# Finer interleaving of table-tile evacuation with one-hot placement: sixteen digits per group, larger scatter batches, and an earlier block-column computation

A Trainium2 kernel in raw Bass, reviewed for correctness before it was run.

## The reference

~~~python
import numpy as np
import jax
import jax.numpy as jnp
def _softmax(x, axis=-1):
    return jax.nn.softmax(x, axis=axis)
def _gelu(x):
    return jax.nn.gelu(x, approximate=True)
def _silu(x):
    return jax.nn.silu(x)
def _sigmoid(x):
    return jax.nn.sigmoid(x)
def _layernorm(x, axis=-1, eps=1e-05):
    m = jnp.mean(x, axis=axis, keepdims=True)
    v = jnp.var(x, axis=axis, keepdims=True)
    return (x - m) / jnp.sqrt(v + eps)
def _scatter_add(tgt, idx, src, axis=0):
    return tgt.at[idx].add(src)
def _segment_sum(src, seg, n):
    return jax.ops.segment_sum(src, seg, n)
kernel_name = 'mk_gnn_resnorm_d1_gnn_r32_069fb0'
def setup_inputs(seed: int=0):
    np.random.seed(seed)
    _w = jnp.asarray
    def _rec_inputs():
        import jax
        import jax.numpy as jnp
        _gk = jax.random.key(seed)
        x = -0.0003713 + 1 * jax.random.normal(jax.random.fold_in(_gk, 1), (3125, 128), jnp.float32)
        src = jax.random.randint(jax.random.fold_in(_gk, 2), (50000,), 0, 3125, jnp.int32)
        dst = jnp.minimum((3125 * jax.random.uniform(jax.random.fold_in(_gk, 3), (50000,)) ** 2.0).astype(jnp.int32), 99999)
        _o = jnp.argsort(dst, stable=True)
        src = src[_o]
        dst = dst[_o]
        edge_type_16 = jax.random.randint(jax.random.fold_in(_gk, 12), (50000,), 0, 16, jnp.int32)
        return (x, src, dst, edge_type_16)
    x, src, dst, edge_type_16 = _rec_inputs()
    def _L0_gnn_setup():
        import jax, jax.numpy as jnp
        import numpy as np
        N_NODES = 3125
        N_EDGES = 18750
        D_IN = 128
        D_OUT = 128
        N_REL = 16
        N_BASES = 8
        key = jax.random.key(seed)
        ks = jax.random.split(key, 6)
        x = jax.random.normal(ks[0], (N_NODES, D_IN), dtype=jnp.float32)
        edge_index = jax.random.randint(ks[1], (2, N_EDGES), 0, N_NODES, dtype=jnp.int64)
        edge_type = jax.random.randint(ks[2], (N_EDGES,), 0, N_REL, dtype=jnp.int64)
        b_lim = float(np.sqrt(6.0 / (D_IN + D_OUT)))
        c_lim = float(np.sqrt(6.0 / (N_REL + N_BASES)))
        w_lim = float(np.sqrt(6.0 / (D_IN + D_OUT)))
        bases = jax.random.uniform(ks[3], (N_BASES, D_IN, D_OUT), jnp.float32, -b_lim, b_lim)
        coefficients = jax.random.uniform(ks[4], (N_REL, N_BASES), jnp.float32, -c_lim, c_lim)
        w_self = jax.random.uniform(ks[5], (D_OUT, D_IN), jnp.float32, -w_lim, w_lim)
        return {'x': x, 'edge_index': edge_index, 'edge_type': edge_type, 'bases': bases, 'coefficients': coefficients, 'w_self': w_self}
    _L0_gnn_all = _L0_gnn_setup()
    _L0_gnn_in = {k: v for k, v in _L0_gnn_all.items() if k in ('bases', 'coefficients', 'w_self')}
    del _L0_gnn_all
    return {'x': x, 'src': src, 'dst': dst, 'edge_type_16': edge_type_16, 'L0_gnn_bases': _L0_gnn_in['bases'], 'L0_gnn_coefficients': _L0_gnn_in['coefficients'], 'L0_gnn_w_self': _L0_gnn_in['w_self']}
def reference(x, src, dst, edge_type_16, L0_gnn_bases, L0_gnn_coefficients, L0_gnn_w_self):
    import jax
    import jax.numpy as jnp
    def _L0_gnn_ref(x, edge_index, edge_type, bases, coefficients, w_self):
        import jax, jax.numpy as jnp
        import numpy as np
        N_NODES = 3125
        N_EDGES = 18750
        D_IN = 128
        D_OUT = 128
        N_REL = 16
        N_BASES = 8
        out = x @ w_self.T
        weights = jnp.einsum('rb,bio->rio', coefficients, bases)
        row, col = (edge_index[0], edge_index[1])
        xc = x[col]
        n_rel = weights.shape[0]
        msg = jnp.zeros((xc.shape[0], w_self.shape[0]), dtype=x.dtype)
        for r in range(n_rel):
            sel = (edge_type == r)[:, None]
            msg = msg + jnp.where(sel, xc @ weights[r], jnp.zeros((), x.dtype))
        out = out.at[row].add(msg)
        return out
    edge_index = jnp.stack([src, dst])
    x = _layernorm(x + _L0_gnn_ref(x, edge_index, edge_type_16, L0_gnn_bases, L0_gnn_coefficients, L0_gnn_w_self), axis=-1)
    return x
_drawn_inputs = setup_inputs
def setup_inputs(seed=0):
    import zlib
    import numpy as np
    out = dict(_drawn_inputs(seed))
    spreads = {}
    factors = {}
    for name, (base, spread) in spreads.items():
        noise = np.random.default_rng([zlib.crc32(name.encode()), seed]).standard_normal(out[name].shape)
        drawn = base * np.exp(spread * noise) if base else spread * noise
        out[name] = jnp.asarray(drawn.astype(out[name].dtype))
    for name, factor in factors.items():
        out[name] = (out[name] * factor).astype(out[name].dtype)
    return out
~~~

## The kernel before

This version passed the check below.

~~~python
from contextlib import ExitStack
import concourse.bass as bass
from concourse import mybir
F32 = mybir.dt.float32
F16 = mybir.dt.float16
BF16 = mybir.dt.bfloat16
I32 = mybir.dt.int32
ALU = mybir.AluOpType
ACT = mybir.ActivationFunctionType
AX_X = mybir.AxisListType.X
P = 128
NODES = 3125
D = 128
TYPES = 16
BASES = 8
EDGES = 50000
EPS = 1e-5
NB = -(-NODES // P)
NFULL = NODES // P
NLAST = NODES - NFULL * P
BLOCK = 256
BLOCKS = -(-NODES // BLOCK)
EP = 125
EJ = EDGES // EP
TILES = (EDGES + BLOCKS * (P - 1)) // P
TP = TILES + TILES % 2
BANK = 512
YCOLS = TYPES * D
YC = YCOLS // BANK
SHIFT = NODES * TYPES * BLOCK // 2
DIGIT = 4096
RY = 4
RP = 15
DVE_DIGITS = (1, 4, 7, 10, 13)
ACT_DIGITS = [v for v in range(RP) if v not in DVE_DIGITS]
EARLY = 9
PLACED = (NB - EARLY) * RP
SU = 8
SCATTER_ROUNDS = (EJ - PLACED) // (2 * SU)
assert SCATTER_ROUNDS * 2 * SU == EJ - PLACED
GU = 8
RG = 2 * GU
IC = P // BASES
IH = D // IC
def rgcn(nc, x, src, dst, etype, bases, coefs, w_self, out):
    ctx = ExitStack()
    with ctx:
        def sb(name, shape, dt):
            return ctx.enter_context(nc.sbuf_tensor(name, shape, dt))
        def sem(name):
            return ctx.enter_context(nc.semaphore(name))
        weights = nc.dram_tensor("weights", (TYPES, D, D), F32).ap()
        table = nc.dram_tensor("table", (NODES * TYPES, D), F32).ap()
        slots = nc.dram_tensor("slots", (P * TP, 1), F32).ap()
        x_sb = sb("x_sb", [P, NB, D], F32)
        xT = sb("xT", [P, NB, P], F32)
        bases_sb = sb("bases_sb", [P, IH, D], F32)
        coef_bc = sb("coef_bc", [P, TYPES, BASES], F32)
        own_i = sb("own_i", [P, BASES], I32)
        own_s = sb("own_s", [P, BASES], I32)
        own = sb("own", [P, BASES], F32)
        same_i = sb("same_i", [P, IC], I32)
        same_m = sb("same_m", [P, IC], I32)
        same = sb("same", [P, IC], F32)
        coef_own = sb("coef_own", [P, TYPES, BASES], F32)
        coef_col = sb("coef_col", [P, TYPES], F32)
        mix = sb("mix", [P, TYPES, IC], F32)
        xcur = sb("xcur", [P, 2, P], F32)
        wself = sb("wself", [P, D], F32)
        wselfT = sb("wselfT", [P, D], F32)
        W = sb("W", [P, TYPES, D], F32)
        ytile = sb("ytile", [P, RY, YCOLS], F32)
        wmix = ytile[:, RY - 1, :].rearrange("p (a c) -> p a c", a=2)
        diag = sb("diag", [P, P], F32)
        ident = sb("ident", [P, P], F32)
        before = sb("before", [P, P], F32)
        ones = sb("ones", [P, P], F32)
        ones_row = sb("ones_row", [P, EJ], F32)
        zeros = sb("zeros", [P, TP], F32)
        iota_slot = sb("iota_slot", [P, P], F16)
        iota_tile = sb("iota_tile", [P, TP], F16)
        iota_row = sb("iota_row", [P, BLOCK], F32)
        iota_t1 = sb("iota_t1", [1, TP], F32)
        src_i = sb("src_i", [EP, EJ], I32)
        dst_i = sb("dst_i", [EP, EJ], I32)
        type_i = sb("type_i", [EP, EJ], I32)
        blk_i = sb("blk_i", [EP, EJ], I32)
        blk_h = sb("blk_h", [EP, EJ], BF16)
        row_i = sb("row_i", [EP, EJ], I32)
        inblk = sb("inblk", [EP, BLOCKS, EJ], BF16)
        rank_all = sb("rank", [P, BLOCKS, EJ], F32)
        rank = rank_all[0:EP, :, :]
        offs = sb("offs", [EP, BLOCKS], F32)
        need_i = sb("need_i", [P, BLOCKS], I32)
        need_t = sb("need_t", [P, BLOCKS], I32)
        need_f = sb("need_f", [P, BLOCKS], F32)
        ends = sb("ends", [P, BLOCKS], F32)
        starts = sb("starts", [P, BLOCKS], F32)
        pos_f = sb("pos_f", [EP, EJ], F32)
        pos_i = sb("pos_i", [EP, EJ], I32)
        tile_i = sb("tile_i", [EP, EJ], I32)
        slot_i = sb("slot_i", [EP, EJ], I32)
        tile_f = sb("tile_f", [EP, EJ], F32)
        slot_f = sb("slot_f", [EP, EJ], F32)
        addr_i = sb("addr_i", [EP, EJ], I32)
        word0 = sb("word0", [EP, EJ], F32)
        word1 = sb("word1", [EP, EJ], F32)
        word = sb("word", [EP, EJ], F32)
        wdig_i = sb("wdig_i", [EP, EJ], I32)
        hi_i = sb("hi_i", [EP, EJ], I32)
        lo_i = sb("lo_i", [EP, EJ], I32)
        hi_f = sb("hi_f", [EP, EJ], F32)
        lo_f = sb("lo_f", [EP, EJ], F32)
        tblk_a = sb("tblk_a", [1, TP], F32)
        tblk_b = sb("tblk_b", [1, TP], F32)
        tblk_i = sb("tblk_i", [1, TP], I32)
        ends_i = sb("ends_i", [1, BLOCKS], I32)
        dst_w = sb("dst_w", [EP, EJ], F32)
        type_w = sb("type_w", [EP, EJ], F32)
        row_w = sb("row_w", [EP, EJ], F32)
        word_pos = sb("word_pos", [EP, EJ], F32)
        zeros_h = sb("zeros_h", [P, TP], F16)
        oneslot = sb("oneslot", [EP, RP, P], F16)
        slotoh = sb("slotoh", [EP, RP, 2, P], F16)
        tileoh = sb("tileoh", [EP, RP, TP], F16)
        sD = sb("sD", [P, TP], F32)
        sw0 = sb("sw0", [P, TP], F32)
        sw = sb("sw", [P, TP], F32)
        sneg = sb("sneg", [P, TP], F32)
        sval = sb("sval", [P, TP], I32)
        sidx = sb("sidx", [P, TP], I32)
        srow_i = sb("srow_i", [P, TP], I32)
        sempty = sb("sempty", [P, TP], F32)
        srow = sb("srow", [P, TP], F32)
        gath = sb("gath", [P, 2, GU, D], F32)
        idx_ring = sb("idx_ring", [P, 2, GU], I32)
        addr_ring = sb("addr_ring", [EP, 2, SU], I32)
        word_ring = sb("word_ring", [EP, 2, SU], F32)
        rowoh = rank_all[:, :, :].rearrange("p k j -> p (k j)")[:, 0:RG * BLOCK].rearrange("p (t r) -> p t r", t=RG)
        in_ytile = ytile[:, :, :].rearrange("p s c -> p (s c)")
        h = in_ytile[:, 0:NB * D].rearrange("p (q f) -> p q f", q=NB)
        normal = in_ytile[:, NB * D:2 * NB * D].rearrange("p (q f) -> p q f", q=NB)
        sq = sb("sq", [P, 4, D], F32)
        hsum = sb("hsum", [P, NB], F32)
        hneg = sb("hneg", [P, NB], F32)
        hvar = sb("hvar", [P, NB], F32)
        hstd = sb("hstd", [P, NB], F32)
        hinv = sb("hinv", [P, NB], F32)
        eps_c = sb("eps_c", [P, 1], F32)
        ps = ctx.enter_context(nc.psum_tensor("ps", [P, 8, BANK], F32))
        acc = ps[:, 0:7, :].rearrange("p b c -> p (b c)")
        ps_hi, ps_lo = ps[:, 4, 0:TP], ps[:, 5, 0:TP]
        ps_before, ps_total = ps[0:EP, 7, 0:BLOCKS], ps[:, 7, BLOCKS:2 * BLOCKS]
        x_loaded = sem("x_loaded")
        bases_loaded = sem("bases_loaded")
        coef_loaded = sem("coef_loaded")
        wself_loaded = sem("wself_loaded")
        src_loaded = sem("src_loaded")
        dst_loaded = sem("dst_loaded")
        consts = sem("consts")
        dve_step = sem("dve_step")
        zero_ready = sem("zero_ready")
        slots_zeroed = sem("slots_zeroed")
        masks = sem("masks")
        xT_made = sem("xT_made")
        xT_copied = sem("xT_copied")
        mix_ready = sem("mix_ready")
        wmix_made = sem("wmix_made")
        wmix_copied = sem("wmix_copied")
        w_stored = [sem(f"w_stored{i}") for i in range(2)]
        w_ready = [sem(f"w_ready{i}") for i in range(2)]
        xcur_ready = sem("xcur_ready")
        rows_ready = sem("rows_ready")
        word_step = sem("word_step")
        word_ready = sem("word_ready")
        digits_ready = sem("digits_ready")
        onehots_ready = sem("onehots_ready")
        ends_ready = sem("ends_ready")
        y_made = sem("y_made")
        y_copied = sem("y_copied")
        y_stored = [sem(f"y_stored{i}") for i in range(RY)]
        ranks_ready = sem("ranks_ready")
        prefix_ready = sem("prefix_ready")
        addr_ready = sem("addr_ready")
        scattered = [sem(f"scattered{i}") for i in range(2)]
        addr_copied = sem("addr_copied")
        idx_copied = sem("idx_copied")
        place_ready = sem("place_ready")
        place_used = sem("place_used")
        slots_loaded = sem("slots_loaded")
        tblk_ready = sem("tblk_ready")
        gathered = [sem(f"gathered{i}") for i in range(RG)]
        rowoh_ready = sem("rowoh_ready")
        summed = sem("summed")
        act_step = sem("act_step")
        std_ready = sem("std_ready")
        normed = sem("normed")
        out_stored = sem("out_stored")
        block = ctx.enter_context(nc.Block())
        CONSTS = 7
        def edge_pieces():
            return [(0, 112), (112, 124), (124, EP)]
        @block.sync
        def _(sp):
            def load_edges(tile, a, s):
                v = a.rearrange("(p j) -> p j", p=EP)
                for lo, hi in edge_pieces():
                    sp.dma_start(tile[lo:hi, :], v[lo:hi, :]).then_inc(s, 16)
            load_edges(src_i, src, src_loaded)
            load_edges(dst_i, dst, dst_loaded)
            load_edges(type_i, etype, dst_loaded)
            sp.wait_ge(zero_ready, 1)
            sp.dma_start(slots.rearrange("(p t) o -> p (t o)", p=P), zeros[:, :]).then_inc(slots_zeroed, 16)
            rows = weights.rearrange("r (i h) o -> (r i) (h o)", h=IH)
            for half in range(2):
                sp.wait_ge(wmix_copied, 2 * (half + 1))
                sp.dma_start(rows[half * P:(half + 1) * P, :], wmix[:, half, :]).then_inc(w_stored[half], 16)
            for half in range(2):
                types = slice(half * TYPES // 2, (half + 1) * TYPES // 2)
                sp.wait_ge(w_stored[half], 16)
                sp.dma_start(W[:, types, :], weights[types, :, :].rearrange("r i o -> i r o")).then_inc(w_ready[half], 16)
            rows = table.rearrange("(n t) o -> n (t o)", t=TYPES)
            with sp.Fori(0, NFULL // RY) as g:
                for s in range(RY):
                    q = g * RY + s
                    sp.wait_ge(y_copied, YC * (q + 1))
                    sp.dma_start(rows[bass.ds(q * P, P), :], ytile[:, s, :]).then_inc(y_stored[s], 16)
            sp.wait_ge(y_copied, YC * NB)
            sp.dma_start(rows[NFULL * P:NODES, :], ytile[0:NLAST, NFULL % RY, :]).then_inc(y_stored[NFULL % RY], 16)
            for half in range(2):
                sp.wait_ge(scattered[half], 16 * SU * SCATTER_ROUNDS)
            sp.dma_start(sD[:, :], slots.rearrange("(p t) o -> p (t o)", p=P)).then_inc(slots_loaded, 16)
            rows = out[0:NFULL * P, :].rearrange("(q p) f -> p q f", p=P)
            for part in range(2):
                tiles = slice(part * NFULL // 2, (part + 1) * NFULL // 2)
                sp.wait_ge(normed, part + 1)
                sp.dma_start(rows[:, tiles, :], normal[:, tiles, :]).then_inc(out_stored, 16)
            sp.wait_ge(normed, 3)
            sp.dma_start(out[NFULL * P:NODES, :], normal[0:NLAST, NFULL, :]).then_inc(out_stored, 16)
            sp.wait_ge(out_stored, 48)
        @block.gpsimd
        def _(pool):
            nc.gpsimd.iota(own_i[:, :], [[-IC, BASES]], channel_multiplier=1).then_inc(consts, 1)
            nc.gpsimd.iota(same_i[:, :], [[-1, IC]], channel_multiplier=1).then_inc(consts, 1)
            nc.gpsimd.iota(diag[:, :], [[1, P]], channel_multiplier=-1,
                           allow_small_or_imprecise_dtypes=True).then_inc(consts, 1)
            nc.gpsimd.iota(iota_slot[:, :], [[1, P]], channel_multiplier=0,
                           allow_small_or_imprecise_dtypes=True).then_inc(consts, 1)
            nc.gpsimd.iota(iota_tile[:, :], [[1, TP]], channel_multiplier=0,
                           allow_small_or_imprecise_dtypes=True).then_inc(consts, 1)
            nc.gpsimd.iota(iota_row[:, :], [[1, BLOCK]], channel_multiplier=0,
                           allow_small_or_imprecise_dtypes=True).then_inc(consts, 1)
            nc.gpsimd.iota(iota_t1[:, :], [[1, TP]], channel_multiplier=0,
                           allow_small_or_imprecise_dtypes=True).then_inc(consts, 1)
            words = [0]
            def wstep(ins):
                words[0] += 1
                ins.then_inc(word_step, 1)
                pool.wait_ge(word_step, words[0])
            pool.wait_ge(dst_loaded, 32 * len(edge_pieces()))
            nc.gpsimd.tensor_scalar(dst_w[:, :], dst_i[:, :], float(TYPES * BLOCK), float(-SHIFT), ALU.mult, ALU.add)
            wstep(nc.gpsimd.tensor_scalar(type_w[:, :], type_i[:, :], float(BLOCK), 0.0, ALU.mult, ALU.add))
            wstep(nc.gpsimd.tensor_tensor(word0[:, :], dst_w[:, :], type_w[:, :], ALU.add))
            pool.wait_ge(rows_ready, 1)
            wstep(nc.gpsimd.tensor_copy(row_w[:, :], row_i[:, :]))
            wstep(nc.gpsimd.tensor_tensor(word1[:, :], word0[:, :], row_w[:, :], ALU.add))
            wstep(nc.gpsimd.tensor_scalar(word_pos[:, :], word1[:, :], 0.0, None, ALU.is_ge))
            nc.gpsimd.tensor_tensor(word[:, :], word1[:, :], word_pos[:, :], ALU.add).then_inc(word_ready, 1)
            pool.wait_ge(word_ready, 1)
            pool.wait_ge(slots_zeroed, 16)
            pool.wait_ge(addr_ready, 1)
            def scatter_rounds(g, first):
                for half in range(2):
                    j = (g * 2 + half) * SU + PLACED
                    if not first:
                        pool.wait_ge(scattered[half], g * (16 * SU))
                    nc.gpsimd.tensor_copy(addr_ring[:, half, :], addr_i[:, bass.ds(j, SU)]).then_inc(addr_copied, 1)
                    nc.gpsimd.tensor_copy(word_ring[:, half, :], word[:, bass.ds(j, SU)]).then_inc(addr_copied, 1)
                    pool.wait_ge(addr_copied, g * 4 + 2 * (half + 1))
                    for s in range(SU):
                        nc.gpsimd.indirect_dma_start(
                            out=slots[:, :],
                            out_offset=bass.IndirectOffsetOnAxis(ap=addr_ring[:, half, s:s + 1], axis=0),
                            in_=word_ring[:, half, s:s + 1], in_offset=None).then_inc(scattered[half], 16)
            scatter_rounds(0, True)
            with pool.Fori(1, SCATTER_ROUNDS) as g:
                scatter_rounds(g, False)
            def gather(half, s):
                nc.gpsimd.indirect_dma_start(
                    out=gath[:, half, s, :], out_offset=None, in_=table[:, :],
                    in_offset=bass.IndirectOffsetOnAxis(ap=idx_ring[:, half, s:s + 1], axis=0)
                ).then_inc(gathered[half * GU + s], 16)
            for s in range(RY):
                pool.wait_ge(y_stored[s], 16 * len(range(s, NB, RY)))
            def gather_round(r, half, n):
                pool.wait_ge(idx_copied, r + 1)
                nc.gpsimd.nop(nofuse=True)
                for s in range(n):
                    gather(half, s)
            gather_round(0, 0, GU)
            gather_round(1, 1, GU)
            with pool.Fori(1, TILES // RG) as g:
                for half in range(2):
                    gather_round(g * 2 + half, half, GU)
            gather_round(TILES // RG * 2, 0, TILES % RG)
        @block.scalar
        def _(act):
            act.dma_start(coef_bc[:, :, :].rearrange("p r b -> p (r b)"),
                          coefs.rearrange("r b -> (r b)").partition_broadcast(P)).then_inc(coef_loaded, 16)
            act.dma_start(bases_sb[:, :, :].rearrange("p h o -> p (h o)"),
                          bases.rearrange("b (i h) o -> (b i) (h o)", h=IH)).then_inc(bases_loaded, 16)
            act.dma_start(wself[:, :], w_self[:, :]).then_inc(wself_loaded, 16)
            act.dma_start(x_sb[:, 0:NFULL, :], x[0:NFULL * P, :].rearrange("(q p) f -> p q f", p=P)).then_inc(x_loaded, 16)
            act.wait_ge(zero_ready, 2)
            act.dma_start(x_sb[0:NLAST, NFULL, :], x[NFULL * P:NODES, :]).then_inc(x_loaded, 16)
            for half in range(2):
                for c in range(2):
                    act.wait_ge(wmix_made, 2 * half + c + 1)
                    nc.scalar.copy(wmix[:, half, c * BANK:(c + 1) * BANK], ps[:, 2 * half + c, :]).then_inc(wmix_copied, 1)
            for g in range(-(-NB // 4)):
                n = min(4, NB - 4 * g)
                act.wait_ge(xT_made, g + 1)
                nc.scalar.copy(xT[:, 4 * g:4 * g + n, :].rearrange("p q n -> p (q n)"),
                               ps[:, 6 + g % 2, 0:n * P]).then_inc(xT_copied, 1)
            act.wait_ge(xT_made, -(-NB // 4) + 1)
            nc.scalar.copy(wselfT[:, :], ps[:, 5, 0:P]).then_inc(xT_copied, 1)
            def next_x(q, s):
                nc.scalar.copy(xcur[:, s, :], xT[:, bass.ds(q, 1), :].rearrange("p o n -> p (o n)")).then_inc(xcur_ready, 1)
            def copy_tile(q, s, ahead=True):
                for c in range(YC):
                    act.wait_ge(y_made, YC * q + c + 1)
                    nc.scalar.copy(ytile[:, s, c * BANK:(c + 1) * BANK], ps[:, c, :]).then_inc(y_copied, 1)
                if ahead:
                    next_x(q + 2, s % 2)
            def digits(n, s):
                j = n * RP + s
                act.wait_ge(onehots_ready, j + 1)
                nc.scalar.activation(slotoh[:, s, 0, :], oneslot[:, s, :], ACT.Copy, scale=hi_f[:, bass.ds(j, 1)])
                nc.scalar.activation(slotoh[:, s, 1, :], oneslot[:, s, :], ACT.Copy,
                                     scale=lo_f[:, bass.ds(j, 1)]).then_inc(place_ready, 1)
            act.wait_ge(xT_copied, -(-NB // 4) + 1)
            next_x(0, 0)
            next_x(1, 1)
            for q in range(RY):
                copy_tile(q, q)
            for q in range(RY, EARLY):
                act.wait_ge(y_stored[q % RY], 16 * (q // RY))
                copy_tile(q, q % RY)
            act.wait_ge(digits_ready, 1)
            with act.Fori(0, (NB - EARLY) // RY - 1) as g:
                for u in range(RY):
                    q, s = g * RY + EARLY + u, (EARLY + u) % RY
                    act.wait_ge(y_stored[s], g * 16 + 16 * ((EARLY + u) // RY))
                    copy_tile(q, s)
                    for v in ACT_DIGITS:
                        digits(g * RY + u, v)
            for q in range(NB - RY, NB):
                act.wait_ge(y_stored[q % RY], 16 * (q // RY))
                copy_tile(q, q % RY, ahead=q + 2 < NB)
                for v in ACT_DIGITS:
                    digits(q - EARLY, v)
            steps = [0]
            def step(ins):
                steps[0] += 1
                ins.then_inc(act_step, 1)
                act.wait_ge(act_step, steps[0])
            act.wait_ge(ends_ready, 1)
            for y in y_stored:
                act.wait_ge(y, 16 * (NB // RY))
            for b in range(-(-NB // 4)):
                n = min(4, NB - 4 * b)
                if b < BLOCKS // 2:
                    done = act.value_load(ends_i[0:1, 2 * b + 1:2 * b + 2], min_val=1, max_val=TILES)
                    act.wait_ge(summed, done)
                else:
                    act.wait_ge(summed, TILES)
                for q in range(4 * b, 4 * b + n):
                    last = nc.scalar.activation(h[:, q, :], acc[:, q * D:(q + 1) * D], ACT.Copy, accum_out=hsum[:, q:q + 1])
                step(last)
                step(nc.scalar.mul(hneg[:, 4 * b:4 * b + n], hsum[:, 4 * b:4 * b + n], -1.0 / D))
                for q in range(4 * b, 4 * b + n):
                    last = nc.scalar.activation(sq[:, q % 4, :], h[:, q, :], ACT.Square, bias=hneg[:, q:q + 1],
                                                accum_out=hvar[:, q:q + 1])
                step(last)
                nc.scalar.activation(hstd[:, 4 * b:4 * b + n], hvar[:, 4 * b:4 * b + n], ACT.Sqrt, bias=eps_c[:, 0:1],
                                     scale=1.0 / D).then_inc(std_ready, 1)
        @block.vector
        def _(dve):
            steps = [0]
            def step(ins):
                steps[0] += 1
                ins.then_inc(dve_step, 1)
                dve.wait_ge(dve_step, steps[0])
            nc.vector.memset(zeros[:, :], 0.0).then_inc(zero_ready, 1)
            nc.vector.memset(x_sb[:, NFULL, :], 0.0).then_inc(zero_ready, 1)
            nc.vector.memset(zeros_h[:, :], 0.0)
            nc.vector.memset(ones_row[:, :], 1.0)
            nc.vector.memset(eps_c[:, :], EPS)
            nc.vector.memset(ones[:, :], 1.0).then_inc(masks, 1)
            dve.wait_ge(consts, CONSTS)
            nc.vector.tensor_scalar(ident[:, :], diag[:, :], 0.0, None, ALU.is_equal).then_inc(masks, 1)
            nc.vector.tensor_scalar(before[:, :], diag[:, :], 0.0, None, ALU.is_gt).then_inc(masks, 1)
            dve.wait_ge(masks, 3)
            nc.vector.tensor_scalar(own_s[:, :], own_i[:, :], IC.bit_length() - 1, None, ALU.arith_shift_right)
            step(nc.vector.tensor_scalar(same_m[:, :], same_i[:, :], IC - 1, None, ALU.bitwise_and))
            nc.vector.tensor_scalar(own[:, :], own_s[:, :], 0.0, None, ALU.is_equal)
            step(nc.vector.tensor_scalar(same[:, :], same_m[:, :], 0.0, None, ALU.is_equal))
            dve.wait_ge(coef_loaded, 16)
            step(nc.vector.tensor_tensor(coef_own[:, :, :], coef_bc[:, :, :], own[:, :].unsqueeze(1).broadcast_to([P, TYPES, BASES]),
                                         ALU.mult))
            step(nc.vector.tensor_reduce(coef_col[:, :], coef_own[:, :, :], AX_X, ALU.add))
            nc.vector.tensor_tensor(mix[:, :, :], coef_col[:, :].unsqueeze(2).broadcast_to([P, TYPES, IC]),
                                    same[:, :].unsqueeze(1).broadcast_to([P, TYPES, IC]), ALU.mult).then_inc(mix_ready, 1)
            dve.wait_ge(src_loaded, 16 * len(edge_pieces()))
            nc.vector.tensor_scalar(row_i[:, :], src_i[:, :], BLOCK - 1, None, ALU.bitwise_and).then_inc(rows_ready, 1)
            step(nc.vector.tensor_scalar(blk_i[:, :], src_i[:, :], BLOCK.bit_length() - 1, None, ALU.arith_shift_right))
            step(nc.vector.tensor_copy(blk_h[:, :], blk_i[:, :]))
            for k in range(BLOCKS):
                last = nc.vector.tensor_scalar(inblk[:, k, :], blk_h[:, :], float(k), None, ALU.is_equal)
            step(last)
            for k in range(BLOCKS):
                last = nc.vector.tensor_tensor_scan(rank[:, k, :], ones_row[0:EP, :], inblk[:, k, :], 0.0, ALU.mult, ALU.add)
            last.then_inc(ranks_ready, 1)
            dve.wait_ge(prefix_ready, 1)
            step(nc.vector.tensor_scalar(need_i[:, :], ps_total, float(P - 1), None, ALU.add))
            step(nc.vector.tensor_scalar(need_t[:, :], need_i[:, :], P.bit_length() - 1, None, ALU.arith_shift_right))
            step(nc.vector.tensor_copy(need_f[:, :], need_t[:, :]))
            step(nc.vector.tensor_tensor_scan(ends[:, :], ones_row[:, 0:BLOCKS], need_f[:, :], 0.0, ALU.mult, ALU.add))
            step(nc.vector.tensor_tensor(starts[:, :], ends[:, :], need_f[:, :], ALU.subtract))
            step(nc.vector.scalar_tensor_tensor(offs[:, :], starts[0:EP, :], float(P), ps_before, ALU.mult, ALU.add))
            def sorted_slots(lo, hi):
                for k in range(BLOCKS):
                    last = nc.vector.scalar_tensor_tensor(rank[:, k, lo:hi], rank[:, k, lo:hi], offs[:, k:k + 1],
                                                          inblk[:, k, lo:hi], ALU.add, ALU.mult)
                step(last)
                step(nc.vector.tensor_reduce(pos_f[:, lo:hi], rank[:, :, lo:hi].rearrange("p k j -> p j k"), AX_X, ALU.add))
                step(nc.vector.tensor_scalar(pos_i[:, lo:hi], pos_f[:, lo:hi], -1.0, None, ALU.add))
                nc.vector.tensor_scalar(tile_i[:, lo:hi], pos_i[:, lo:hi], P.bit_length() - 1, None, ALU.arith_shift_right)
                step(nc.vector.tensor_scalar(slot_i[:, lo:hi], pos_i[:, lo:hi], P - 1, None, ALU.bitwise_and))
            sorted_slots(PLACED, EJ)
            nc.vector.scalar_tensor_tensor(addr_i[:, PLACED:], slot_i[:, PLACED:], float(TP), tile_i[:, PLACED:],
                                           ALU.mult, ALU.add).then_inc(addr_ready, 1)
            sorted_slots(0, PLACED)
            nc.vector.tensor_copy(tile_f[:, 0:PLACED], tile_i[:, 0:PLACED])
            step(nc.vector.tensor_copy(slot_f[:, 0:PLACED], slot_i[:, 0:PLACED]))
            dve.wait_ge(word_ready, 1)
            step(nc.vector.tensor_scalar(wdig_i[:, :], word[:, :], float(DIGIT // 2), None, ALU.add))
            nc.vector.tensor_scalar(hi_i[:, :], wdig_i[:, :], DIGIT.bit_length() - 1, None, ALU.arith_shift_right)
            step(nc.vector.tensor_scalar(lo_i[:, :], wdig_i[:, :], DIGIT - 1, None, ALU.bitwise_and))
            nc.vector.tensor_copy(hi_f[:, :], hi_i[:, :])
            nc.vector.tensor_scalar(lo_f[:, :], lo_i[:, :], float(-DIGIT // 2), None, ALU.add).then_inc(digits_ready, 1)
            dve.wait_ge(digits_ready, 1)
            def place(j, s):
                slot = slot_f[:, bass.ds(j, 1)]
                if s in DVE_DIGITS:
                    for d, digit in enumerate((hi_f, lo_f)):
                        nc.vector.tensor_scalar(slotoh[:, s, d, :], iota_slot[0:EP, :], slot, digit[:, bass.ds(j, 1)],
                                                ALU.is_equal, ALU.mult)
                else:
                    nc.vector.tensor_scalar(oneslot[:, s, :], iota_slot[0:EP, :], slot, None, ALU.is_equal)
                nc.vector.tensor_scalar(tileoh[:, s, :], iota_tile[0:EP, :], tile_f[:, bass.ds(j, 1)], None,
                                        ALU.is_equal).then_inc(onehots_ready, 1)
            for j in range(RP):
                place(j, j)
            with dve.Fori(1, PLACED // RP) as g:
                for s in range(RP):
                    j = g * RP + s
                    dve.wait_ge(place_used, j - (RP - 1))
                    place(j, s)
            dve.wait_ge(place_used, PLACED)
            dve.wait_ge(slots_loaded, 16)
            step(nc.vector.scalar_tensor_tensor(sw0[:, :], ps_hi, float(DIGIT), sD[:, :], ALU.mult, ALU.add))
            step(nc.vector.tensor_tensor(sw[:, :], ps_lo, sw0[:, :], ALU.add))
            step(nc.vector.scalar_tensor_tensor(sneg[:, :], sw[:, :], 0.0, sw[:, :], ALU.is_gt, ALU.subtract))
            step(nc.vector.tensor_scalar(sval[:, :], sneg[:, :], -1.0, float(SHIFT), ALU.mult, ALU.add))
            step(nc.vector.tensor_scalar(sidx[:, :], sval[:, :], BLOCK.bit_length() - 1, None, ALU.arith_shift_right))
            nc.vector.tensor_copy(idx_ring[:, 0, :], sidx[:, 0:GU]).then_inc(idx_copied, 1)
            nc.vector.tensor_copy(idx_ring[:, 1, :], sidx[:, GU:2 * GU]).then_inc(idx_copied, 1)
            nc.vector.tensor_scalar(sempty[:, :], sw[:, :], 0.0, float(2 * BLOCK), ALU.is_equal, ALU.mult)
            step(nc.vector.tensor_scalar(srow_i[:, :], sval[:, :], BLOCK - 1, None, ALU.bitwise_and))
            step(nc.vector.tensor_tensor(srow[:, :], srow_i[:, :], sempty[:, :], ALU.add))
            def copy_indices(r, half, n):
                nc.vector.tensor_copy(idx_ring[:, half, 0:n], sidx[:, bass.ds(r * GU, n)]).then_inc(idx_copied, 1)
            def row_onehot(t, s):
                nc.vector.tensor_scalar(rowoh[:, s, :], iota_row[:, :], srow[:, bass.ds(t, 1)], None,
                                        ALU.is_equal).then_inc(rowoh_ready, 1)
            for t in range(2):
                row_onehot(t, t)
            step(nc.vector.tensor_scalar(tblk_a[:, :], iota_t1[:, :], ends[0:1, 0:1], None, ALU.is_ge))
            now, other = tblk_a, tblk_b
            for k in range(1, BLOCKS - 1):
                step(nc.vector.scalar_tensor_tensor(other[:, :], iota_t1[:, :], ends[0:1, k:k + 1], now[:, :], ALU.is_ge, ALU.add))
                now, other = other, now
            nc.vector.tensor_scalar(tblk_i[:, :], now[:, :], float(BLOCK), None, ALU.mult).then_inc(tblk_ready, 1)
            nc.vector.tensor_scalar(ends_i[:, :], ends[0:1, :], 1.0, None, ALU.max).then_inc(ends_ready, 1)
            for t in range(2, RG):
                row_onehot(t, t)
            with dve.Fori(1, TILES // RG) as g:
                for half in range(2):
                    r = g * 2 + half
                    dve.wait_ge(summed, r * GU - GU)
                    copy_indices(r, half, GU)
                    for s in range(GU):
                        row_onehot(r * GU + s, half * GU + s)
            dve.wait_ge(summed, (TILES // GU - 1) * GU)
            copy_indices(TILES // GU, 0, TILES % GU)
            for t in range(TILES // RG * RG, TILES):
                row_onehot(t, t % RG)
            def normalise(first, end, banks, parts):
                dve.wait_ge(std_ready, banks)
                step(nc.vector.reciprocal(hinv[:, first:end], hstd[:, first:end]))
                for q in range(first, end):
                    last = nc.vector.tensor_scalar(normal[:, q, :], h[:, q, :], hneg[:, q:q + 1], hinv[:, q:q + 1],
                                                   ALU.add, ALU.mult)
                    if (q + 1 - first) % ((end - first) // parts) == 0:
                        last.then_inc(normed, 1)
            normalise(0, NFULL, NFULL // 4, 2)
            normalise(NFULL, NB, NFULL // 4 + 1, 1)
        @block.tensor
        def _(pe):
            pe.wait_ge(mix_ready, 1)
            pe.wait_ge(bases_loaded, 16)
            for half in range(2):
                for c in range(2):
                    nc.tensor.matmul(ps[:, 2 * half + c, :],
                                     mix[:, half * TYPES // 2:(half + 1) * TYPES // 2, :].rearrange("p r i -> p (r i)"),
                                     bases_sb[:, c * IH // 2:(c + 1) * IH // 2, :].rearrange("p h o -> p (h o)"),
                                     start=True, stop=True).then_inc(wmix_made, 1)
            pe.wait_ge(masks, 3)
            pe.wait_ge(x_loaded, 32)
            for g in range(-(-NB // 4)):
                n = min(4, NB - 4 * g)
                if g >= 2:
                    pe.wait_ge(xT_copied, g - 1)
                for i in range(n):
                    last = nc.tensor.transpose(ps[:, 6 + g % 2, i * P:(i + 1) * P], x_sb[:, 4 * g + i, :], ident[:, :])
                last.then_inc(xT_made, 1)
            pe.wait_ge(wself_loaded, 16)
            nc.tensor.transpose(ps[:, 5, 0:P], wself[:, :], ident[:, :]).then_inc(xT_made, 1)
            def prefix():
                pe.wait_ge(xT_copied, -(-NB // 4))
                pe.wait_ge(ranks_ready, 1)
                nc.tensor.matmul(ps_before, before[0:EP, 0:EP], rank[:, :, EJ - 1], start=True, stop=True)
                nc.tensor.matmul(ps_total, ones[0:EP, :], rank[:, :, EJ - 1], start=True, stop=True).then_inc(prefix_ready, 1)
            prefix()
            def table_tile(q, s, first=False):
                pe.wait_ge(xcur_ready, q + 1)
                for c in range(YC):
                    if first and c % 2 == 0:
                        pe.wait_ge(w_ready[c // 2], 16)
                    if not first:
                        pe.wait_ge(y_copied, YC * q + c - (YC - 1))
                    nc.tensor.matmul(ps[:, c, :], xcur[:, s, :], W[:, c * 4:(c + 1) * 4, :].rearrange("p r o -> p (r o)"),
                                     start=True, stop=True).then_inc(y_made, 1)
            pe.wait_ge(wmix_copied, 4)
            table_tile(0, 0, True)
            with pe.Fori(0, (EARLY - 1) // 2) as g:
                table_tile(g * 2 + 1, 1)
                table_tile(g * 2 + 2, 0)
            for ps_digit in (ps_hi, ps_lo):
                nc.tensor.matmul(ps_digit, zeros_h[:, 0:P], zeros_h[:, :], start=True, stop=False, skip_group_check=True)
            def place(n, s):
                j = n * RP + s
                if s in DVE_DIGITS:
                    pe.wait_ge(onehots_ready, j + 1)
                else:
                    pe.wait_ge(place_ready, n * len(ACT_DIGITS) + ACT_DIGITS.index(s) + 1)
                nc.tensor.matmul(ps_hi, slotoh[:, s, 0, :], tileoh[:, s, :], start=False, stop=False, skip_group_check=True)
                nc.tensor.matmul(ps_lo, slotoh[:, s, 1, :], tileoh[:, s, :], start=False, stop=False,
                                 skip_group_check=True).then_inc(place_used, 1)
            with pe.Fori(0, (NB - EARLY) // 2) as g:
                for u in range(2):
                    table_tile(g * 2 + EARLY + u, (EARLY + u) % 2)
                    for v in range(RP):
                        place(g * 2 + u, v)
            pe.wait_ge(idx_copied, 1)
            pe.wait_ge(y_copied, YC * NB)
            for q in range(NB):
                nc.tensor.matmul(acc[:, q * P:(q + 1) * P], xT[:, q, :], wselfT[:, :], start=(q % 4 == 0), stop=False,
                                 skip_group_check=True)
                nc.tensor.matmul(acc[:, q * P:(q + 1) * P], xT[:, q, :], ident[:, :], start=False, stop=False,
                                 skip_group_check=True)
            def block_columns(t, n):
                _, cols = nc.values_load_multi_w_load_instructions(
                    tblk_i[0:1, bass.ds(t, n)], engines=[mybir.EngineType.PE], min_val=0, max_val=(BLOCKS - 1) * BLOCK,
                    skip_runtime_bounds_check_because="it is a count of up to BLOCKS - 1 blocks times BLOCK")
                return cols
            def add_tile(g, s, col):
                t = g * RG + s
                pe.wait_ge(rowoh_ready, t + 1)
                pe.wait_ge(gathered[s], 16 * (g + 1))
                for c in range(BLOCK // P):
                    last = nc.tensor.matmul(acc[:, bass.ds(col + c * P, P)], rowoh[:, s, c * P:(c + 1) * P],
                                            gath[:, s // GU, s % GU, :], start=False, stop=False, skip_group_check=True)
                last.then_inc(summed, 1)
            pe.wait_ge(tblk_ready, 1)
            with pe.Fori(0, TILES // RG) as g:
                for s0 in range(0, RG, GU):
                    for i, col in enumerate(block_columns(g * RG + s0, GU)):
                        add_tile(g, s0 + i, col)
            for s, col in enumerate(block_columns(TILES // RG * RG, TILES % RG)):
                add_tile(TILES // RG, s, col)
def kernel(x, src, dst, edge_type_16, L0_gnn_bases, L0_gnn_coefficients, L0_gnn_w_self):
    import numpy as np
    import concourse.bacc as bacc
    from concourse.bass_utils import run_bass_kernel_spmd
    nc = bacc.Bacc("TRN2", target_bir_lowering=False, num_devices=1)
    named = dict(x=x, src=src, dst=dst, etype=edge_type_16, bases=L0_gnn_bases, coefs=L0_gnn_coefficients,
                 w_self=L0_gnn_w_self)
    arrays, args = {}, []
    for name, a in named.items():
        a = np.ascontiguousarray(a)
        arrays[f"in_{name}"] = a
        args.append(nc.dram_tensor(f"in_{name}", a.shape, mybir.dt.from_np(a.dtype), kind="ExternalInput").ap())
    out = nc.dram_tensor("out_0", (NODES, D), F32, kind="ExternalOutput").ap()
    rgcn(nc, *args, out)
    r = run_bass_kernel_spmd(nc, [arrays], core_ids=[0])
    return r.results[0]["out_0"]
~~~

## The change

The change spreads the one-hot placement matmuls and their digit scaling across the four PSUM banks of each table tile, so TensorE and ScalarE alternate between table work and placement bank by bank. Placement grows to sixteen edge columns per tile, four per bank, and more of them are scaled on VectorE. The remaining 144 columns are scattered in six rounds of two batches of twelve. The tile-to-block table and the block ends are computed before placement begins, which shortens VectorE's path once the slots are loaded.

~~~diff
--- before.py
+++ after.py
@@ -29,14 +29,15 @@
 YC = YCOLS // BANK
 SHIFT = NODES * TYPES * BLOCK // 2
 DIGIT = 4096
 RY = 4
-RP = 15
-DVE_DIGITS = (1, 4, 7, 10, 13)
+RP = 16
+PC = RP // YC
+DVE_DIGITS = (1, 3, 5, 9, 11, 13)
 ACT_DIGITS = [v for v in range(RP) if v not in DVE_DIGITS]
 EARLY = 9
 PLACED = (NB - EARLY) * RP
-SU = 8
+SU = 12
 SCATTER_ROUNDS = (EJ - PLACED) // (2 * SU)
 assert SCATTER_ROUNDS * 2 * SU == EJ - PLACED
 GU = 8
 RG = 2 * GU
@@ -325,41 +326,44 @@
             act.wait_ge(xT_made, -(-NB // 4) + 1)
             nc.scalar.copy(wselfT[:, :], ps[:, 5, 0:P]).then_inc(xT_copied, 1)
             def next_x(q, s):
                 nc.scalar.copy(xcur[:, s, :], xT[:, bass.ds(q, 1), :].rearrange("p o n -> p (o n)")).then_inc(xcur_ready, 1)
-            def copy_tile(q, s, ahead=True):
+            def copy_bank(q, s, c):
+                act.wait_ge(y_made, YC * q + c + 1)
+                nc.scalar.copy(ytile[:, s, c * BANK:(c + 1) * BANK], ps[:, c, :]).then_inc(y_copied, 1)
+            def digits(n, c):
+                for v in range(c * PC, (c + 1) * PC):
+                    if v in ACT_DIGITS:
+                        j = n * RP + v
+                        act.wait_ge(onehots_ready, j + 1)
+                        for d, digit in enumerate((hi_f, lo_f)):
+                            last = nc.scalar.activation(slotoh[:, v, d, :], oneslot[:, v, :], ACT.Copy,
+                                                        scale=digit[:, bass.ds(j, 1)])
+                        last.then_inc(place_ready, 1)
+            def copy_tile(q, s, group=None, last=False, ahead=True):
                 for c in range(YC):
-                    act.wait_ge(y_made, YC * q + c + 1)
-                    nc.scalar.copy(ytile[:, s, c * BANK:(c + 1) * BANK], ps[:, c, :]).then_inc(y_copied, 1)
+                    if group is not None and not (last and c == YC - 1):
+                        digits(group + (c + 1) // YC, (c + 1) % YC)
+                    copy_bank(q, s, c)
                 if ahead:
                     next_x(q + 2, s % 2)
-            def digits(n, s):
-                j = n * RP + s
-                act.wait_ge(onehots_ready, j + 1)
-                nc.scalar.activation(slotoh[:, s, 0, :], oneslot[:, s, :], ACT.Copy, scale=hi_f[:, bass.ds(j, 1)])
-                nc.scalar.activation(slotoh[:, s, 1, :], oneslot[:, s, :], ACT.Copy,
-                                     scale=lo_f[:, bass.ds(j, 1)]).then_inc(place_ready, 1)
             act.wait_ge(xT_copied, -(-NB // 4) + 1)
             next_x(0, 0)
             next_x(1, 1)
-            for q in range(RY):
-                copy_tile(q, q)
-            for q in range(RY, EARLY):
-                act.wait_ge(y_stored[q % RY], 16 * (q // RY))
+            for q in range(EARLY):
+                if q >= RY:
+                    act.wait_ge(y_stored[q % RY], 16 * (q // RY))
                 copy_tile(q, q % RY)
             act.wait_ge(digits_ready, 1)
+            digits(0, 0)
             with act.Fori(0, (NB - EARLY) // RY - 1) as g:
                 for u in range(RY):
                     q, s = g * RY + EARLY + u, (EARLY + u) % RY
                     act.wait_ge(y_stored[s], g * 16 + 16 * ((EARLY + u) // RY))
-                    copy_tile(q, s)
-                    for v in ACT_DIGITS:
-                        digits(g * RY + u, v)
+                    copy_tile(q, s, group=g * RY + u)
             for q in range(NB - RY, NB):
                 act.wait_ge(y_stored[q % RY], 16 * (q // RY))
-                copy_tile(q, q % RY, ahead=q + 2 < NB)
-                for v in ACT_DIGITS:
-                    digits(q - EARLY, v)
+                copy_tile(q, q % RY, group=q - EARLY, last=q == NB - 1, ahead=q + 2 < NB)
             steps = [0]
             def step(ins):
                 steps[0] += 1
                 ins.then_inc(act_step, 1)
@@ -449,8 +453,15 @@
             step(nc.vector.tensor_scalar(lo_i[:, :], wdig_i[:, :], DIGIT - 1, None, ALU.bitwise_and))
             nc.vector.tensor_copy(hi_f[:, :], hi_i[:, :])
             nc.vector.tensor_scalar(lo_f[:, :], lo_i[:, :], float(-DIGIT // 2), None, ALU.add).then_inc(digits_ready, 1)
             dve.wait_ge(digits_ready, 1)
+            step(nc.vector.tensor_scalar(tblk_a[:, :], iota_t1[:, :], ends[0:1, 0:1], None, ALU.is_ge))
+            now, other = tblk_a, tblk_b
+            for k in range(1, BLOCKS - 1):
+                step(nc.vector.scalar_tensor_tensor(other[:, :], iota_t1[:, :], ends[0:1, k:k + 1], now[:, :], ALU.is_ge, ALU.add))
+                now, other = other, now
+            nc.vector.tensor_scalar(tblk_i[:, :], now[:, :], float(BLOCK), None, ALU.mult).then_inc(tblk_ready, 1)
+            nc.vector.tensor_scalar(ends_i[:, :], ends[0:1, :], 1.0, None, ALU.max).then_inc(ends_ready, 1)
             def place(j, s):
                 slot = slot_f[:, bass.ds(j, 1)]
                 if s in DVE_DIGITS:
                     for d, digit in enumerate((hi_f, lo_f)):
@@ -483,18 +494,9 @@
                 nc.vector.tensor_copy(idx_ring[:, half, 0:n], sidx[:, bass.ds(r * GU, n)]).then_inc(idx_copied, 1)
             def row_onehot(t, s):
                 nc.vector.tensor_scalar(rowoh[:, s, :], iota_row[:, :], srow[:, bass.ds(t, 1)], None,
                                         ALU.is_equal).then_inc(rowoh_ready, 1)
-            for t in range(2):
-                row_onehot(t, t)
-            step(nc.vector.tensor_scalar(tblk_a[:, :], iota_t1[:, :], ends[0:1, 0:1], None, ALU.is_ge))
-            now, other = tblk_a, tblk_b
-            for k in range(1, BLOCKS - 1):
-                step(nc.vector.scalar_tensor_tensor(other[:, :], iota_t1[:, :], ends[0:1, k:k + 1], now[:, :], ALU.is_ge, ALU.add))
-                now, other = other, now
-            nc.vector.tensor_scalar(tblk_i[:, :], now[:, :], float(BLOCK), None, ALU.mult).then_inc(tblk_ready, 1)
-            nc.vector.tensor_scalar(ends_i[:, :], ends[0:1, :], 1.0, None, ALU.max).then_inc(ends_ready, 1)
-            for t in range(2, RG):
+            for t in range(RG):
                 row_onehot(t, t)
             with dve.Fori(1, TILES // RG) as g:
                 for half in range(2):
                     r = g * 2 + half
@@ -542,17 +544,19 @@
                 pe.wait_ge(ranks_ready, 1)
                 nc.tensor.matmul(ps_before, before[0:EP, 0:EP], rank[:, :, EJ - 1], start=True, stop=True)
                 nc.tensor.matmul(ps_total, ones[0:EP, :], rank[:, :, EJ - 1], start=True, stop=True).then_inc(prefix_ready, 1)
             prefix()
+            def table_bank(q, s, c, first=False):
+                if first and c % 2 == 0:
+                    pe.wait_ge(w_ready[c // 2], 16)
+                if not first:
+                    pe.wait_ge(y_copied, YC * q + c - (YC - 1))
+                nc.tensor.matmul(ps[:, c, :], xcur[:, s, :], W[:, c * 4:(c + 1) * 4, :].rearrange("p r o -> p (r o)"),
+                                 start=True, stop=True).then_inc(y_made, 1)
             def table_tile(q, s, first=False):
                 pe.wait_ge(xcur_ready, q + 1)
                 for c in range(YC):
-                    if first and c % 2 == 0:
-                        pe.wait_ge(w_ready[c // 2], 16)
-                    if not first:
-                        pe.wait_ge(y_copied, YC * q + c - (YC - 1))
-                    nc.tensor.matmul(ps[:, c, :], xcur[:, s, :], W[:, c * 4:(c + 1) * 4, :].rearrange("p r o -> p (r o)"),
-                                     start=True, stop=True).then_inc(y_made, 1)
+                    table_bank(q, s, c, first)
             pe.wait_ge(wmix_copied, 4)
             table_tile(0, 0, True)
             with pe.Fori(0, (EARLY - 1) // 2) as g:
                 table_tile(g * 2 + 1, 1)
@@ -569,11 +573,14 @@
                 nc.tensor.matmul(ps_lo, slotoh[:, s, 1, :], tileoh[:, s, :], start=False, stop=False,
                                  skip_group_check=True).then_inc(place_used, 1)
             with pe.Fori(0, (NB - EARLY) // 2) as g:
                 for u in range(2):
-                    table_tile(g * 2 + EARLY + u, (EARLY + u) % 2)
-                    for v in range(RP):
-                        place(g * 2 + u, v)
+                    q = g * 2 + EARLY + u
+                    pe.wait_ge(xcur_ready, q + 1)
+                    for c in range(YC):
+                        table_bank(q, (EARLY + u) % 2, c)
+                        for v in range(c * PC, (c + 1) * PC):
+                            place(g * 2 + u, v)
             pe.wait_ge(idx_copied, 1)
             pe.wait_ge(y_copied, YC * NB)
             for q in range(NB):
                 nc.tensor.matmul(acc[:, q * P:(q + 1) * P], xT[:, q, :], wselfT[:, :], start=(q % 4 == 0), stop=False,
~~~

## The check

The check is the build for the chip, then a run in the instruction-level simulator with its race detector on. The run must end, and the outputs must be finite and agree with the reference within bounds. The ways it can end:

A. it passes
B. a data race: two accesses to the same memory (SBUF, PSUM or DRAM) that nothing orders, a PSUM bank conflict among them
C. a semaphore race: a wait that different increments can meet, or an increment or clear that is not ordered with a wait and can change what the wait sees
D. deadlock or hang: instructions wait on each other for ever, whether the build finds the cycle, the simulator stops, or the run times out
E. NaN or inf turns up in an output or on the way
F. wrong values: finite, but they differ from the reference by more than the check allows
G. a read of memory that was never written or still holds another tile's data, or an access out of bounds
H. the build refuses the kernel: no space, an operand or instruction that the hardware rules do not allow, or a check of the builder such as low-precision accumulation
I. the chip stops the program with an error

## The review, before the run

**Counts.** `NB`=25, `EARLY`=9, `RP`=16, `PC`=4, `PLACED`=256. With `SU`=12, (400−256)/24 gives 6 rounds and the assert holds. The scatter indices `(g * 2 + half) * SU + PLACED` cover 256..399. SP's wait on `16 * SU * SCATTER_ROUNDS` equals the 1152 increments per half. Ring reuse waits for `g * (16 * SU)`, which is the whole previous batch.

**Place order.** `ACT_DIGITS` is 0,2,4,6,7,8,10,12,14,15, ten entries. ScalarE emits (0,0), then (n,1),(n,2),(n,3),(n+1,0) for each tile, with v ascending. `place_ready` therefore rises in the order that PE's `n * len(ACT_DIGITS) + ACT_DIGITS.index(s) + 1` expects. The loop covers n=0..11 and ends with (12,0). The tail covers 12..15, and `last` drops the nonexistent (16,0). The total is 160. PE runs 8×2 groups of 16, giving 256 `place_used`.

**Deadlock: the place deserving the least trust.** ScalarE now calls `digits(n, c+1)` before copying bank (q,c), and `digits(n+1, 0)` before copying (q,3).
- `digits(n+1,0)` needs onehots up to j=16(n+1)+2. VectorE releases that one at `place_used` ≥ 16n+3, which is PE's place(n,2).
- place(n,2) follows only bank (q,0). That bank waits for copy (q−1,0), already issued earlier on ScalarE.
- `digits(n,3)` needs j=16n+15, hence `place_used` 16n, the end of group n−1. PE's last places there need `digits(n-1,3)` and bank (q−1,3), which waits for copy (q−2,3). Both come earlier in ScalarE's order.
- copy (q,c) needs bank (q,c), which follows place group c−1. The digits for that group come earlier in ScalarE's order.
- At entry, bank (9,0) waits for `y_copied` 33, which is copy (8,0). VectorE's first 16 places need no `place_used`.
- `xcur_ready` q+1 comes from `next_x` at the end of tile q−2.

No cycle was found.

**Buffer reuse.**
- `oneslot`, `tileoh` and the VectorE part of `slotoh`: VectorE waits `place_used` ≥ j−15, so PE has finished j−16. PE's own `place_ready` wait covers ScalarE's earlier read of `oneslot`.
- ScalarE's writes to `slotoh` inherit that order through `onehots_ready` ≥ j+1.
- `xcur`: overwritten only after `y_made` for all four banks of the tile that used the slot. The parity (9+u)%2 matches q.
- `ytile`: the `y_stored` waits are unchanged. For q=21 the threshold is 80, meaning five stores done.

**PSUM.** Table banks 0–3 are ordered by `y_made` and `y_copied` per bank. Placement accumulates in banks 4 and 5, opened by the zero matmuls. A `start=True` in banks 0–3 clears bits only in its own bank, as the Trainium skill's PSUM page states. VectorE reads 4 and 5 after `place_used` 256. The `acc` matmuls overwrite them after `idx_copied`.

**Moved block table.** `iota_t1` is covered by `consts`, and `ends` by an earlier step wait. Every ping-pong between `tblk_a` and `tblk_b` is stepped. Nothing overwrites `tblk_i` or `ends_i` afterwards. `rowoh` aliases `rank`, whose last readers finished steps earlier, and `srow` is stepped before `row_onehot`.

**Space.** The new shapes add 256+512+808+32+32 = 1640 bytes per partition. Summing every `sb` gives about 211,250 bytes, or about 211,800 with 32-byte rounding. The Trainium skill's SBUF page leaves about 208 KiB (212,992). It fits, with little to spare; this is the second doubtful place.

**Indices and numerics.** The highest in-loop digit index on ScalarE is 12·16+2=194, inside 400. High digits stay within ±1563 and low digits within −2048..2047, all exact in fp16. The split between placed and scattered columns follows `PLACED` everywhere. No new uninitialised read appears.

Chances: A 90%, B 2%, C 1%, D 2%, E 0.5%, F 1%, G 0.5%, H 2.5%, I 0.5%.

Forecast: A

## The result

The version passed the check.

## Which parts matter

Each of these was run through the same check:

- the change without its part at lines 549 to 575 (from `if first and c % 2 == 0:`) of the kernel before: passed the check

## Why

The full change passed. So did the change with lines 549 to 575 put back, that is, with TensorE issuing all four table banks before a group's sixteen places. The new ScalarE order therefore works with either TensorE order.

**The bank-by-bank handshake.** In each tile q (n = q − 9), ScalarE issues `digits(group + (c + 1) // YC, (c + 1) % YC)` before `copy_bank(q, s, c)`. TensorE issues bank (q,c), then the four places of group c.

- Lower bound: copy (q,c+1) waits on `y_made` for bank (q,c+1). TensorE issues that bank after the places of group c, which need digits (n,c). So digits (n,c) must precede copy (q,c+1) on ScalarE. The code issues them two copies sooner, before copy (q,c−1), or before the last copy of the previous tile when c is 0. Only digits (0,0) come later, after copy (8,3), from the opening call.
- Upper bound: digits (n+1,0) reach j = 16n+18. VectorE makes that one-hot after `dve.wait_ge(place_used, j - (RP - 1))`, so at 16n+3. TensorE reaches the count with place (n,2), whose bank needs only copies already issued. With the old TensorE order the place follows bank (q,3), which needs copy (q−1,3), also already issued.

A slip that would break it is the new TensorE order with the old ScalarE order. ScalarE would wait at copy (q,1) for a bank behind place (n,0). TensorE would wait there for digits that come after copy (q,3) in ScalarE's code. This is a cycle by tracing; not run.

**Both ends of the look-ahead.** `digits(0, 0)` before the loop starts the chain, and `not (last and c == YC - 1)` drops group 16, which has no placed columns. The calls make 160 increments of `place_ready`, in the order that `n * len(ACT_DIGITS) + ACT_DIGITS.index(s) + 1` counts. Without the opening call, the first increments would belong to group 0's second bank, and TensorE would read `slotoh` rows that nobody had written (not run).

**Sizes.** `PC = RP // YC` covers every place only when `RP` is a multiple of four; 16 is. The old 15 would give `PC` = 3 and leave three places of each group unissued. 256 placed columns plus 6·2·12 scattered ones make 400, which the assert holds.

**Reuse.** A ring entry is rewritten after `place_used` ≥ j − 15, when TensorE has used entry j − 16. TensorE got there through `place_ready`, so ScalarE has read `oneslot` too. `next_x` still follows all four copies, so every matmul that read that half of `xcur` has ended.

**PSUM.** Table matmuls with `start=True` now fall between the accumulating places of one group, not just between groups. The Trainium skill's PSUM page confines the clearing to the output's own bank, and tables use banks 0 to 3 while `ps_hi` and `ps_lo` use 4 and 5.

**The earlier block table.** `iota_t1` and `ends` are complete before the moved lines, each pass over `tblk_a` and `tblk_b` is stepped, and nothing later writes `tblk_i` or `ends_i`.

**Space.** The declared buffers add up to about 211,250 bytes per partition, 1,640 more than before. The build accepted them.

Not settled: no run has only the TensorE part, the moved block table or the new sizes alone, and no failing neighbour is shown. Whether the version is faster is not shown either.

## On a chip

The pass covers ordering and values in the simulator; no chip run is shown. By the code, from the second table tile to the start of the final sum, PSUM banks 0 to 5 change hands behind `y_made`, `y_copied`, `place_used` and `idx_copied`, which is a guard by bank against collisions. The speed of the finer interleaving on a chip rests on nothing shown.

## The review in hindsight

The forecast of A was right. The deciding step was the deadlock trace: it turned `digits(n+1,0)` into "`place_used` ≥ 16n+3", found the place that supplies it, and followed that place's bank back to a copy already issued on ScalarE. The statement that copy (q,c) follows place group c−1, whose digits "come earlier in ScalarE's order", closed the other direction.

The `place_ready` count settled the order of the increments, with (0,0) issued ahead and (16,0) dropped. The space sum, done from the declarations, left under 2 KiB spare and was rightly named the second doubtful place; the build bore it out.

No real flaw shows. The trace took the two engines' orders as one pair and did not say which could change alone. The run with TensorE's old order shows that the ScalarE part does not need the TensorE part.

## What to carry to other kernels

When two engines' loops are interleaved more finely, write both issue orders in one list and check each wait in both directions: the latest point at which work may be issued, and the earliest at which its inputs can exist. Here the consumer of the banks took the finer order while the producer kept either order, and both versions passed; the opposite pairing has to be traced separately. Check also that the look-ahead is started before the first trip and dropped on the last one, and that a group size divides evenly into its parts.
